# A change to a kernel

A Trainium2 kernel in raw Bass. Each change is traced through the code before it is run; then its result is given, and at the end why.

## The inputs

From the reference program:

~~~python
kernel_name = 'mk_gnn_ffn_d1_gnn_r32_b0f516'
~~~

The reference program's inputs, by name, type and shape:

~~~text
x: float32 [3125, 256]
src: int32 [53125]
dst: int32 [53125]
L0_gnn_Wq: float32 [256, 256]
L0_gnn_bq: float32 [256]
L0_gnn_Wk: float32 [256, 256]
L0_gnn_bk: float32 [256]
L0_gnn_Wv: float32 [256, 256]
L0_gnn_bv: float32 [256]
L0_gnn_Wskip: float32 [256, 256]
L0_gnn_bskip: float32 [256]
L0_gnn_ln1_g: float32 [256]
L0_gnn_ln1_b: float32 [256]
L0_gnn_W1: float32 [256, 1024]
L0_gnn_b1: float32 [1024]
L0_gnn_W2: float32 [1024, 256]
L0_gnn_b2: float32 [256]
L0_gnn_ln2_g: float32 [256]
L0_gnn_ln2_b: float32 [256]
L0_ffn_Wr: float32 [256, 8]
L0_ffn_br: float32 [8]
L0_ffn_W1: float32 [8, 256, 256]
L0_ffn_b1: float32 [8, 256]
L0_ffn_g1: float32 [8, 256]
L0_ffn_be1: float32 [8, 256]
L0_ffn_m1: float32 [8, 256]
L0_ffn_v1: float32 [8, 256]
L0_ffn_W2: float32 [8, 256, 256]
L0_ffn_b2: float32 [8, 256]
L0_ffn_g2: float32 [8, 256]
L0_ffn_be2: float32 [8, 256]
L0_ffn_m2: float32 [8, 256]
L0_ffn_v2: float32 [8, 256]
L0_ffn_Wo: float32 [8, 256, 256]
L0_ffn_bo: float32 [8, 256]
~~~

## The kernel

This version passes the check below. Parts that the changes do not touch are left out, as marked.

~~~python
from contextlib import ExitStack
import concourse.bass as bass
from concourse import mybir
F32 = mybir.dt.float32
BF16 = mybir.dt.bfloat16
F32R = mybir.dt.float32r
I32 = mybir.dt.int32
ALU = mybir.AluOpType
ACT = mybir.ActivationFunctionType
AX = mybir.AxisListType
P = 128
N, HID, E = 3125, 256, 53125
H, D = 4, 64
FF = 4 * HID
NB, BP = 25, 128
# ... lines 16 to 19 left out
LT = 2
TL = LT * P
TILES = (E + TL - 1) // TL
TG, TP = 2, TILES // 2
STEPS = TILES + NB - 1
CP = 8
C = STEPS // CP
SG, SP_ = 2, STEPS // 2
W = LT * CP
CR = 4
RING = CR * CP
R = H * W
# ... lines 32 to 35 left out
FAR = 8192.0
PV_LAG = CP + 6
# ... lines 38 to 45 stand in the diff
NC = len(CH)
NPT = NC * FC
# ... lines 48 to 68 left out
SCALE = float(D) ** -0.5
def held(eng, turn):
    eng.sem_inc(turn, 1)
def project(nc, ctx, io, keep):
    c = ExitStack()
    with c:
        def sb(name, shape, dt=F32):
            return c.enter_context(nc.sbuf_tensor(name, shape, dt))
        def pb(name, shape):
            return c.enter_context(nc.psum_tensor(name, shape, F32))
# ... lines 79 to 85 stand in the diff
        bqf = sb("bqf", [P, 2 * HID])
        st = sb("st", [BP, NB, 6])
# ... lines 88 to 92 left out
        dint = sb("dint", [TP, TG, TL], I32)
        sint = sb("sint", [TP, TG, TL], I32)
        pint = sb("pint", [TP, 1], I32)
        pf = sb("pf", [TP, TG, 1])
        ne = sb("ne", [TP, TG, TL])
        rec = sb("rec", [TP, TG, 3 * TL])
        io25 = sb("io25", [TP, NB], I32)
        io25f = sb("io25f", [TP, NB])
        before = sb("before", [TP, TG, NB])
        ioS = sb("ioS", [NB, STEPS], I32)
        ioSf = sb("ioSf", [NB, STEPS])
        ioG = sb("ioG", [SP_, SG], I32)
        ioGf = sb("ioGf", [SP_, SG])
        first = sb("first", [NB, 1])
        begun = sb("begun", [NB, STEPS])
        bs = sb("bs", [SP_, SG])
        bm = sb("bm", [SP_, SG])
# ... lines 110 to 115 stand in the diff
        v1 = sb("v1", [P, LT * STEPS])
        v2 = sb("v2", [P, LT * STEPS])
        iop = sb("iop", [P, 1], I32)
        iof = sb("iof", [P, P], I32)
        psKV = [pb(f"psKV{b}", [P, 512]) for b in range(3)]
        psT = [pb(f"psT{b}", [P, 512]) for b in range(2)]
        psX = [pb(f"psX{b}", [P, 512]) for b in range(3)]
# ... lines 123 to 126 left out
        s_drel = keep["s_drel"] = sem("s_drel")
        s_init, s_iota, s_const, s_pad = sem("s_init"), sem("s_iota"), sem("s_const"), sem("s_pad")
        s_st, s_mv, s_ve, s_rs = sem("s_st"), sem("s_mv"), sem("s_ve"), sem("s_rs")
        s_xn, s_tr, s_xt, s_pr, s_row = sem("s_xn"), sem("s_tr"), sem("s_xt"), sem("s_pr"), sem("s_row")
        s_vf, s_vs = sem("s_vf"), sem("s_vs")
# ... lines 132 to 137 stand in the diff
        acc, wqs, bqs, onesr = keep["acc"], keep["wqs"], keep["bqs"], keep["onesr"]
        x_v = io["x"][0:FULL * BP].rearrange("(t p) d -> p t d", p=BP)
# ... lines 140 to 146 stand in the diff
        def by_step(row):
            return row.rearrange("p (s l) -> p l s", l=LT)
# ... lines 149 to 155 stand in the diff
            def piece(k):
                a, b = XP[k]
# ... lines 158 to 185 left out
            for t in range(NB):
                store(t)
# ... lines 188 to 196 stand in the diff
            nc.gpsimd.iota(iof[:, :], pattern=[[1, P]], base=0, channel_multiplier=0).then_inc(s_iota, 1)
            nc.gpsimd.memset(dint[:, 1, :], int(FAR)).then_inc(s_init, 1)
# ... lines 199 to 204 left out
            nc.gpsimd.iota(ioS[:, :], pattern=[[1, STEPS]], base=0, channel_multiplier=0).then_inc(s_iota, 1)
            nc.gpsimd.iota(ioG[:, :], pattern=[[SP_, SG]], base=0, channel_multiplier=1).then_inc(s_iota, 1)
# ... lines 207 to 223 left out
            for g in range(SG):
                nc.gpsimd.indirect_dma_start(
                    out=grec[:, g, :], out_offset=None, in_=io["rec"],
# ... lines 227 to 232 stand in the diff
            pool.wait_ge(s_vs, 2)
            nc.gpsimd.tensor_tensor(vf[:, :, :], vf[:, :, :], mhv[:, :, :], ALU.pow)
        @block.scalar
        def _(act):
            act.dma_start(wkv[:, :, 0:HID], io["L0_gnn_Wk"].rearrange("(k p) n -> p k n", p=P)).then_inc(s_wkv, 16)
            act.dma_start(wkv[:, :, HID:2 * HID], io["L0_gnn_Wv"].rearrange("(k p) n -> p k n", p=P)).then_inc(s_wkv, 16)
            act.dma_start(bkv[:, 0:HID], io["L0_gnn_bk"].partition_broadcast(BP)).then_inc(s_bkv, 16)
            act.dma_start(bkv[:, HID:2 * HID], io["L0_gnn_bv"].partition_broadcast(BP)).then_inc(s_bkv, 16)
# ... lines 241 to 243 left out
            for t in range(NB):
                part(t)
                if t == 3:
# ... lines 247 to 251 left out
                    for r in (0, 32):
                        act.dma_start(bqf[r:r + 1, 0:HID], io["L0_gnn_bq"].partition_broadcast(1)).then_inc(s_bqs, 16)
                        act.dma_start(bqf[r:r + 1, HID:2 * HID], io["L0_gnn_bskip"].partition_broadcast(1)).then_inc(s_bqs, 16)
# ... lines 255 to 267 left out
        def _(pe):
# ... lines 269 to 286 left out
            for t in range(NB):
# ... lines 288 to 296 left out
                if t == AT_TILES:
# ... lines 298 to 301 left out
                    nc.tensor.matmul(psX[2][0:1, 0:STEPS], ones[0:NB, 0:1], begun[:, :], start=True, stop=True).then_inc(s_tabpe, 1)
# ... lines 303 to 322 left out
        def _(dve):
            dve.wait_ge(s_iota, 2)
            nc.vector.tensor_copy(iotaP[:, :], iop[:, :]).then_inc(s_const, 1)
            nc.vector.tensor_copy(iotaF[:, :], iof[:, :]).then_inc(s_const, 1)
            nc.vector.memset(ones[:, :], 1.0).then_inc(s_const, 1)
            dve.wait_ge(s_const, 3)
            nc.vector.tensor_scalar(ident[:, :], iotaF[:, :], iotaP[:, 0:1], None, ALU.is_equal).then_inc(s_const, 1)
# ... lines 330 to 338 left out
            def norm(t):
# ... lines 340 to 344 left out
                nc.vector.tensor_scalar(xn[:, t % 4, :], xs[:, t, :], mv[:, t, 0:1], rs[:, t:t + 1],
                                        ALU.subtract, ALU.mult).then_inc(s_xn, 1)
# ... lines 347 to 355 left out
            def records():
                dve.wait_ge(s_ed, 128)
                nc.vector.tensor_copy(rec[:, :, 0:TL], sint[:, :, :]).then_inc(s_made, 1)
                nc.vector.tensor_copy(rec[:, :, TL:2 * TL], dint[:, :, :]).then_inc(s_made, 1)
                nc.vector.tensor_copy(pf[:, 0, :], pint[:, :]).then_inc(s_ne, 1)
                nc.vector.tensor_copy(pf[:, 1, :], dint[:, 0, TL - 1:TL]).then_inc(s_ne, 1)
# ... lines 362 to 365 left out
                nc.vector.tensor_tensor(ne[:, :, 1:TL], rec[:, :, TL + 1:2 * TL], rec[:, :, TL:2 * TL - 1], ALU.not_equal).then_inc(s_ne, 1)
                nc.vector.tensor_tensor(ne[:, :, 0:1], rec[:, :, TL:TL + 1], pf[:, :, :], ALU.not_equal).then_inc(s_ne, 1)
                dve.wait_ge(s_const, 5)
                nc.vector.tensor_tensor(before[:, :, :], io25f[:, :].unsqueeze(1).broadcast_to([TP, TG, NB]),
                                        rec[:, :, 2 * TL - 1:2 * TL].broadcast_to([TP, TG, NB]), ALU.is_gt).then_inc(s_before, 1)
                dve.wait_ge(s_ne, 4)
                nc.vector.tensor_scalar(rec[:, :, 2 * TL:3 * TL], ne[:, :, :], NEG, None, ALU.mult).then_inc(s_made, 1)
                nc.vector.tensor_copy(ioSf[:, :], ioS[:, :]).then_inc(s_const, 1)
                nc.vector.tensor_copy(ioGf[:, :], ioG[:, :]).then_inc(s_const, 1)
            def firsts():
                dve.wait_ge(s_tabpe, 1)
                dve.wait_ge(s_const, 7)
                nc.vector.tensor_tensor(first[:, :], psX[0][0:NB, 0:1], iotaP[0:NB, :], ALU.add).then_inc(s_begun, 1)
                dve.wait_ge(s_begun, 1)
                nc.vector.tensor_scalar(begun[:, :], ioSf[:, :], first[:, 0:1], None, ALU.is_ge).then_inc(s_begun, 1)
            def tiles():
                dve.wait_ge(s_tabpe, 2)
                nc.vector.tensor_scalar(bs[:, :], psX[1][0:SP_, 0:SG], -1.0, None, ALU.add).then_inc(s_tile, 1)
                nc.vector.tensor_scalar(keep["brow"][:, :], psX[2][0:1, 0:STEPS], -1.0, None, ALU.add)
                dve.wait_ge(s_tile, 1)
                nc.vector.tensor_tensor(tidx[:, :], ioGf[:, :], bs[:, :], ALU.subtract).then_inc(s_tile, 1)
                nc.vector.tensor_scalar(bm[:, :], bs[:, :], -float(BP), None, ALU.mult).then_inc(s_tile, 1)
                nc.vector.memset(n0row[:, :], NEG)
                nc.vector.memset(one[:, :], 1.0)
            def query_rows():
# ... lines 391 to 398 left out
                nc.vector.tensor_tensor(bqs[32:33, :], bqf[32:33, :], bqs[32:33, :], ALU.subtract)
            def relative():
# ... lines 401 to 414 stand in the diff
                dve.wait_ge(s_tabpe, 3)
                nc.vector.tensor_copy(by_step(keep["dstR"][:, :]), as_made(psX[1], P)).then_inc(s_dstR, 1)
                nc.vector.tensor_scalar(by_step(v1[:, :]), as_made(psX[1], P), 0.0, NEG, ALU.is_lt, ALU.mult).then_inc(s_dstR, 1)
                nc.vector.tensor_scalar(by_step(v2[:, :]), as_made(psX[1], P), BP - 1.0, NEG, ALU.is_gt, ALU.mult).then_inc(s_dstR, 1)
            def ends():
                dve.wait_ge(s_tabpe, 4)
                dve.wait_ge(s_edge, 2)
                nc.vector.tensor_copy(by_step(n0row[:, 0:LT * STEPS]), as_made(psX[1], 1)).then_inc(s_edge, 1)
# ... lines 423 to 425 left out
            nxt = n0row[:, 1:LT * STEPS + 1].rearrange("p (c w) -> p c w", w=W)
            pasts = pbrow[:, :].rearrange("p (c w) -> p c w", w=W)
# ... lines 428 to 468 left out
def attend(nc, ctx, io, keep):
    c = ExitStack()
    with c:
        def sb(name, shape, dt=F32):
            return c.enter_context(nc.sbuf_tensor(name, shape, dt))
        def pb(name, shape):
            return c.enter_context(nc.psum_tensor(name, shape, F32))
        def sem(name):
            return ctx.enter_context(nc.semaphore(name))
        ident, iotaF, iotaP, one = keep["ident"], keep["iotaF"], keep["iotaP"], keep["one"]
        q3, acc, brow = keep["q3"], keep["acc"], keep["brow"]
        wqs, bqs, onesr = keep["wqs"], keep["bqs"], keep["onesr"]
        s_kvo, s_drel = keep["s_kvo"], keep["s_drel"]
        dstR, valN = keep["dstR"], keep["valN"]
        ring = sb("ring", [P, W, CR + 1, HALFW])
# ... lines 484 to 489 stand in the diff
        alpha = sb("alpha", [P, 2, H, W])
        alm = sb("alm", [P, H, W])
        dif = sb("dif", [P, H, W])
# ... lines 493 to 499 left out
        carry = sb("carry", [1, H, W + 1])
        back = sb("back", [1, H, W + 1])
        iv = sb("iv", [1, H, W])
        inh = sb("inh", [1, H, W])
# ... lines 504 to 506 left out
        fac = sb("fac", [BP, H])
        qst = sb("qst", [BP, 2, 2 * HID])
# ... lines 509 to 514 stand in the diff
        s_set = sem("s_set")
# ... lines 516 to 522 stand in the diff
        s_pvd = sem("s_pv_dve")
        s_pv, s_oh, s_ohp, s_agg, s_acc = sem("s_pv"), sem("s_oh"), sem("s_oh_pool"), sem("s_agg"), sem("s_acc")
        s_qp, s_qhi, s_qr1, s_qmid, s_qlo = sem("s_qp"), sem("s_qhi"), sem("s_qr1"), sem("s_qmid"), sem("s_qlo")
        s_qres, s_zero = sem("s_qres"), sem("s_zero")
        s_reso = [sem(f"s_reso{b}") for b in range(2)]
# ... lines 528 to 534 stand in the diff
                at(place // RING, place % RING, place < RING)
        def live(i, j, fresh, lag=0):
            return 0 <= RING * i + j - lag < STEPS
        def staged(i, j, fresh):
            return live(i, j - j % CP, fresh, CP)
        def onehot(b, k):
            if b < STEPS - NO:
# ... lines 542 to 547 stand in the diff
        def _(sp):
            def fetch(cc, par, fresh):
# ... lines 550 to 561 stand in the diff
                store(t)
            fetch(2, 0, False)
# ... lines 564 to 569 left out
            sp.dma_start(wqs[:, :, :].rearrange("p k (t d) -> p (k t) d", d=HID)[:, 0:CH[0], :], res_v[:, 0:CH[0], :]).then_inc(s_res, 16)
            sp.dma_start(keep["gf"][:, :, :].rearrange("p (k q) n -> p k (q n)", k=KC),
                         io["L0_gnn_W1"].rearrange("(k p) n -> p k n", p=P)).then_inc(s_w1, 16)
            for n, a in (("g1b", "ln1_g"), ("be1", "ln1_b")):
                sp.dma_start(keep[n][:, :], io["L0_gnn_" + a].partition_broadcast(BP)).then_inc(s_row, 16)
            sp.dma_start(keep["b2f"][0:2, :], io["L0_gnn_b2"].partition_broadcast(2)).then_inc(s_row, 16)
            sp.dma_start(keep["b1r"][:, :], io["L0_gnn_b1"].rearrange("(c p) -> c p", p=P)).then_inc(s_row, 16)
            sp.dma_start(io["roots"].rearrange("l (q b) -> q l b", b=16), keep["vf"][:, :, :]).then_inc(s_hvd, 16)
            for cc in range(CR, C):
                fetch(cc, cc % 2, False)
            for b in range(2):
                sp.wait_ge(s_reso[b], 16 * len(range(b, NB, 2)))
        @block.gpsimd
        def _(pool):
            def at(i, j, fresh):
                if not live(i, j, fresh):
                    return
                step = RING * i + j
# ... lines 588 to 590 left out
                if not (fresh and j < CP):
                    pool.wait_ge(s_prod, step - CP + 1)
                if not (fresh and j < RING - CP):
                    pool.wait_ge(s_agg, step - (RING - CP) + 1)
# ... lines 595 to 601 left out
            for b in range(LATE, STEPS - NO):
                pool.wait_ge(s_agg, b - NO + 1)
                for k in range(LT):
                    last = nc.gpsimd.tensor_scalar(onehot(b, k), iotaF[:, 0:BP], dstR[:, LT * b + k:LT * b + k + 1],
                                                   None, ALU.is_equal)
                last.then_inc(s_ohp, 1)
        @block.scalar
        def _(act):
            def project_out(t):
# ... lines 611 to 614 left out
                nc.scalar.activation(qst[:, t % 2, :], psA[t % NA][:, :], ACT.Copy).then_inc(s_qres, 1)
                act.wait_ge(s_qres, t + 1)
                nc.scalar.activation(q3[:, 0, t, :], qst[:, t % 2, 0:HID], ACT.Copy).then_inc(s_qhi, 1)
                nc.scalar.activation(acc[:, t, 0:HID].rearrange("p (k n) -> p k n", k=KC),
                                     iotaF[:, :].unsqueeze(1).broadcast_to([P, KC, P]), ACT.Copy, scale=0.0).then_inc(s_zero, 1)
                act.wait_ge(s_qr1, t + 1)
                nc.scalar.activation(q3[:, 1, t, :], qst[:, t % 2, 0:HID], ACT.Copy).then_inc(s_qmid, 1)
# ... lines 622 to 632 stand in the diff
                    if jj == 0:
                        if m == 0:
# ... lines 635 to 641 left out
                    if jj == 6:
# ... lines 643 to 645 left out
                        out = ring[:, :, (j // CP - 1) % CR, :].rearrange("p w (h e) -> p h w e", h=H)[:, :, :, D]
                        nc.scalar.activation(out, dif[:, :, :], ACT.Exp, scale=SCALE).then_inc(s_exp, 1)
                if live(i, j, fresh, PV_LAG):
# ... lines 649 to 657 left out
        def blocks(engine, first):
            n = min(CP, STEPS - first)
            _, got = nc.values_load_multi_w_load_instructions(
                brow[0:1, first:first + n], engines=[engine], min_val=0, max_val=NB - 1,
                skip_runtime_bounds_check_because="a step's block is a count of block borders, made on the chip between 0 and NB - 1")
            return got
        @block.tensor
        def _(pe):
            held = {}
# ... lines 667 to 673 stand in the diff
                    pe.wait_ge(s_prod, step - NQ + 1)
                if jj == 0:
                    held[0] = blocks(mybir.EngineType.PE, step)
                blk = held[0][jj]
# ... lines 678 to 684 stand in the diff
            def marks(m):
                pe.wait_ge(s_stc, m + 1)
                nc.tensor.transpose(psM[0:R, P:2 * P], stc[:, m % 2, :, :].rearrange("p h w -> p (h w)"), ident[:, :])
            def rest(i, j, fresh):
                m = CR * i + j // CP - 1
                jj = j % CP if staged(i, j, fresh) else None
                if live(i, j, fresh, SUM_LAG):
                    b = RING * i + j - SUM_LAG
                    sj = (j - SUM_LAG) % RING
                    pe.wait_ge(s_pv, b + 1)
                    if b >= STEPS - PV_LAG:
                        pe.wait_ge(s_pvd, b - (STEPS - PV_LAG) + 1)
                    if b < LATE:
                        pe.wait_ge(s_oh, b + 1)
                    elif b < STEPS - NO:
                        pe.wait_ge(s_ohp, b - LATE + 1)
                    else:
                        pe.wait_ge(s_oh, LATE + (b - (STEPS - NO)) // 2 + 1)
                    if fresh and j == SUM_LAG:
                        pe.wait_ge(s_qres, NB)
                    if not (fresh and j < SUM_LAG + NA):
                        pe.wait_ge(s_acc, b - NA + 1)
# ... lines 707 to 717 left out
                if jj == 1:
                    pe.wait_ge(s_mv, NV * m + V_F1)
                    nc.tensor.matmul(tails[:, :, 1:W + 1], F1[:, P - 1:P], ident[0:R, 0:R], start=True, stop=True).then_inc(s_mp, 1)
# ... lines 721 to 724 left out
                if jj == 3:
                    pe.wait_ge(s_mv, NV * m + V_B1)
                    nc.tensor.matmul(heads[:, :, 0:W], B1[:, 0:1], ident[0:R, 0:R], start=True, stop=True).then_inc(s_mp, 1)
                if jj == 4:
# ... lines 729 to 731 left out
                if jj == 5:
                    pe.wait_ge(s_mv, NV * m + V_G)
                    nc.tensor.transpose(psM[:, GM:GM + R], Gm[:, :], ident[0:R, 0:R]).then_inc(s_mp, 1)
                if jj == 6:
# ... lines 736 to 740 left out
            def project(t):
                if t >= NA:
                    pe.wait_ge(s_qres, t - NA + 1)
# ... lines 744 to 759 stand in the diff
                    rest(i - 1, RING - 1, False)
            walk(at)
        @block.vector
        def _(dve):
            held = {}
# ... lines 765 to 775 stand in the diff
                nc.vector.tensor_tensor(qst[:, t % 2, 0:HID], qst[:, t % 2, 0:HID], q3[:, 0, t, :], ALU.subtract).then_inc(s_qr1, 1)
            def lowest(t):
                dve.wait_ge(s_qmid, t + 1)
                nc.vector.tensor_tensor(q3[:, 2, t, :], qst[:, t % 2, 0:HID], q3[:, 1, t, :], ALU.subtract).then_inc(s_qlo, 1)
# ... lines 780 to 789 stand in the diff
                mv, mp = NV * m, NT * m
                at = (j % CP, part)
                def seen(n):
                    dve.wait_ge(s_mv, mv + n)
                if at == (0, 0):
                    dve.wait_ge(s_alpha, CP * m + CP)
                    nc.vector.tensor_tensor(alm[:, :, :], alpha[:, mpar, :, :],
                                            valN[:, bass.ds(W * m, W)].unsqueeze(1).broadcast_to([P, H, W]), ALU.add).then_inc(s_mv, 1)
# ... lines 798 to 808 left out
                if at == (2, 2):
                    seen(V_CARRY)
                    nc.vector.tensor_copy(inh[:, :, :], carry[:, :, 0:W]).then_inc(s_mv, 1)
# ... lines 812 to 828 left out
                if at == (4, 2):
                    seen(V_BACK)
                    nc.vector.tensor_tensor(iv[:, :, :], back[:, :, 1:W + 1],
                                            keep["nxt"][:, bass.ds(m, 1), :].broadcast_to([1, H, W]), ALU.add).then_inc(s_mv, 1)
                    nc.vector.tensor_tensor(fd[:, :], tails[:, :, 0], back[:, :, 0], ALU.subtract).then_inc(s_mv, 1)
                if at == (5, 0):
                    seen(V_FD)
                    nc.vector.tensor_scalar(fm[:, :], fd[:, :], 0.0, None, ALU.min).then_inc(s_mv, 1)
                    nc.vector.tensor_scalar(oh0[:, :], iotaF[0:1, 0:BP], dstR[0:1, bass.ds(W * m, 1)], None,
                                            ALU.is_equal).then_inc(s_mv, 1)
                    dve.wait_ge(s_mp, mp + T_IV)
                    nc.vector.tensor_copy(tails[:, :, 0], carry[:, :, W]).then_inc(s_mv, 1)
# ... lines 841 to 845 left out
                if at == (6, 0):
                    dve.wait_ge(s_mp, mp + T_OUT)
                    nc.vector.tensor_tensor(dif[:, :, :], alm[:, :, :], psM[:, GM:GM + R].rearrange("p (h w) -> p h w", h=H),
                                            ALU.subtract).then_inc(s_mv, 1)
                if at == (7, 0):
                    dve.wait_ge(s_mp, mp + T_FAC)
                    at_noh = (j // CP - 1) % CR
                    nc.vector.tensor_scalar(fac[:, :], psM[0:BP, FAC:FAC + H], noh[:, at_noh:at_noh + 1], None,
                                            ALU.add).then_inc(s_mv, 1)
            def at(i, j, fresh):
                step = RING * i + j
                cc, q, jj = CR * i + j // CP, j // CP, j % CP
                now = staged(i, j, fresh)
                if live(i, j, fresh, ADD_LAG):
                    b = step - ADD_LAG
                    blk = held[0][b % CP]
                if live(i, j, fresh):
                    dve.wait_ge(s_kv[jj], 16 * LT * (cc + 1))
                    dve.wait_ge(s_qe, step + 1)
# ... lines 865 to 871 stand in the diff
                if shared(i, j) and live(i, j, fresh, PV_LAG):
                    bp = step - PV_LAG
                    sp_ = (j - PV_LAG) % RING
                    dve.wait_ge(s_exp, bp // CP + 1)
                    row = ring[:, LT * (sp_ % CP) + 1, sp_ // CP, :].rearrange("p (h e) -> p h e", h=H)
                    nc.vector.tensor_tensor(row[:, :, 0:D], row[:, :, 0:D], row[:, :, D:HW_].broadcast_to([P, H, D]),
                                            ALU.mult).then_inc(s_pvd, 1)
                if live(i, j, fresh, SUM_LAG - 1) and not shared(i, j):
                    bo = step - SUM_LAG + 1
                    sj = (j - SUM_LAG + 1) % RING
                    if not (fresh and j < SUM_LAG - 1 + NO):
                        dve.wait_ge(s_agg, bo - NO + 1)
                    nc.vector.tensor_tensor(oh[:, sj % NO, :, :], iotaF[:, 0:BP].unsqueeze(1).broadcast_to([P, LT, BP]),
                                            dstR[:, bass.ds(LT * bo, LT)].unsqueeze(2).broadcast_to([P, LT, BP]),
# ... lines 886 to 893 stand in the diff
                    if not (fresh and j < ADD_LAG + 1):
                        dve.wait_ge(s_acc, b)
                    if sj % CP == 0:
                        dve.wait_ge(s_resc, CR * i + (j - ADD_LAG) // CP + 1)
                    row = acc[:, bass.ds(blk, 1), :].rearrange("p a d -> p (a d)")
                    nc.vector.tensor_tensor(row, row, psA[sj % NA][0:BP, 0:HALFW], ALU.add).then_inc(s_acc, 1)
                if now:
                    maximum(i, j, 2)
                if live(i, j, fresh):
                    dve.wait_ge(s_prod, step + 1)
                    nc.vector.tensor_reduce(alpha[:, q % 2, :, LT * jj:LT * jj + LT].rearrange("p h w -> p w h"),
                                            prod[:, j % 2, :].rearrange("p (k h d) -> p k h d", k=LT, h=H), AX.X, ALU.add
                                            ).then_inc(s_alpha, 1)
                if 0 <= step - (STEPS + 1) < NO // 2:
                    n = step - (STEPS + 1)
                    t = LT * (STEPS - NO + 2 * n)
                    dve.wait_ge(s_alpha, STEPS)
                    nc.vector.tensor_tensor(prod[:, n, :].rearrange("p (k n) -> p k n", n=BP),
                                            iotaF[:, 0:BP].unsqueeze(1).broadcast_to([P, 2 * LT, BP]),
                                            dstR[:, t:t + 2 * LT].unsqueeze(2).broadcast_to([P, 2 * LT, BP]),
                                            ALU.is_equal).then_inc(s_oh, 1)
# ... lines 915 to 918 left out
                if (j - ADD_LAG + 1) % CP == 0 and live(i, j, fresh, ADD_LAG - 1):
# ... lines 920 to 929 left out
                    nc.vector.tensor_tensor(row, row, fac[:, :].unsqueeze(2).broadcast_to([BP, H, HW_]), ALU.mult).then_inc(s_resc, 1)
            walk(at)
def tail(nc, ctx, io, keep):
    c = ExitStack()
    with c:
        def sb(name, shape, dt=F32):
            return c.enter_context(nc.sbuf_tensor(name, shape, dt))
        def pb(name, shape):
            return c.enter_context(nc.psum_tensor(name, shape, F32))
        def sem(name):
            return ctx.enter_context(nc.semaphore(name))
        ident, iotaF, iotaP, acc, scT = keep["ident"], keep["iotaF"], keep["iotaP"], keep["acc"], keep["scT"]
# ... lines 942 to 991 left out
        s_w1, s_row, s_hvd, s_res = keep["s_w1"], keep["s_row"], keep["s_hvd"], keep["s_res"]
# ... lines 993 to 1041 left out
        F_USES = [("F", p, 0) for p in range(NPT)] + [("L1", 0, m) for m in range(KC)]
# ... lines 1043 to 1070 left out
        def _(sp):
            def residual(g):
                if g >= 2:
                    sp.wait_ge(s_yr, g)
                sp.dma_start(res[:, 0:size(g), :], res_v[:, blocks(g), :]).then_inc(s_res, 16)
# ... lines 1076 to 1094 left out
            for t, a in ((g2b, "ln2_g"), (be2, "ln2_b")):
                sp.dma_start(t[:, :], io["L0_gnn_" + a].partition_broadcast(BP)).then_inc(s_row2, 16)
# ... lines 1097 to 1101 left out
            sp.dma_start(br[:, :], io["L0_ffn_br"].partition_broadcast(BP)).then_inc(s_wr, 16)
# ... lines 1103 to 1123 left out
        def _(pool):
# ... lines 1125 to 1128 left out
            def columns(kind, g, k):
# ... lines 1130 to 1133 left out
                nc.gpsimd.tensor_tensor(low, tf[:, n % 2, 0:cols(g)], high, ALU.subtract).then_inc(s_tl, 1)
            def gelu_low(p):
                g = p // FC
                pool.wait_ge(s_ev, p + 1)
                nc.gpsimd.tensor_tensor(gTl[:, p % 4, 0:cols(g)], gf[:, p % 4, 0:cols(g)], gTh[:, p % 4, 0:cols(g)],
                                        ALU.subtract).then_inc(s_gl, 1)
# ... lines 1140 to 1194 left out
        def _(act):
# ... lines 1196 to 1212 left out
            def slot_free(n):
                if n >= 4:
                    kind, i, m = F_USES[n - 4]
# ... lines 1216 to 1227 left out
            def hidden(layer, i):
                e, g = i // NC, i % NC
                for m in range(KC):
# ... lines 1231 to 1235 left out
                    bias, scale = scT[:, 2 * layer - 1, col:col + 1], scT[:, 2 * layer - 2, col:col + 1]
# ... lines 1237 to 1472 left out
        def _(dve):
# ... lines 1474 to 1560 left out
            def shift(g):
# ... lines 1562 to 1565 left out
                nc.vector.scalar_tensor_tensor(out=nm[:, 0:n], in0=mv[:, 2, 0:n, 0], scalar=-1.0, in1=rs[:, 2, 0:n],
                                               op0=ALU.mult, op1=ALU.mult).then_inc(s_nm, 1)
# ... lines 1568 to 1575 left out
            def softmax_in(part, a, b):
# ... lines 1577 to 1580 left out
                nc.vector.tensor_tensor(lg[:, a:b, :], lg[:, a:b, :], mx[:, a:b].unsqueeze(2).broadcast_to([BP, b - a, NE]),
                                        ALU.subtract).then_inc(s_lg, 1)
            def softmax_out(part, a, b):
# ... lines 1584 to 1588 left out
                nc.vector.tensor_tensor(wt[:, a:b, :], lg[:, a:b, :], mx[:, a:b].unsqueeze(2).broadcast_to([BP, b - a, NE]),
                                        ALU.mult).then_inc(s_wt, 1)
# ... lines 1591 to 1611 left out
            def bias_added(g):
                dve.wait_ge(s_ob, before(g, o_at["bias", g, 0]) + 1)
# ... lines 1614 to 1619 left out
            def across(g):
# ... lines 1621 to 1624 left out
                nc.vector.tensor_tensor(wTl[:, g % 2, 0:w], psT[0:NE, 0:w], wTh[:, g % 2, 0:w], ALU.subtract).then_inc(s_pd, 1)
# ... lines 1626 to 1634 left out
            def w1_low(a, q):
                at = slice(q % 2 * CW, (q % 2 + 1) * CW)
                dve.wait_ge(s_wh, a + 1)
                nc.vector.tensor_tensor(w1l[:, q // 2, at], gf[:, q, :], w1h[:, q // 2, at], ALU.subtract).then_inc(s_wd, 1)
# ... lines 1639 to 1650 left out
            nc.vector.tensor_scalar(row0[:, :], iotaP[:, 0:1], -1.0, 1.0, ALU.mult, ALU.add).then_inc(s_b2, 1)
            dve.wait_ge(s_b2, 2)
            nc.vector.tensor_tensor(b2f[:, :], b2f[:, :], b2a[:, :], ALU.subtract).then_inc(s_b2, 1)
            dve.wait_ge(s_b2, 3)
            nc.vector.tensor_scalar(b2a[:, :], b2a[:, :], row0[:, 0:1], None, ALU.mult).then_inc(s_b2, 1)
# ... lines 1656 to 1661 left out
            for q in range(4):
                dve.wait_ge(s_wh, 5 + q)
                nc.vector.tensor_tensor(w2l[:, 2 * q:2 * q + 2, :], we[:, q, :].rearrange("p (m n) -> p m n", m=2),
                                        w2h[:, 2 * q:2 * q + 2, :], ALU.subtract).then_inc(s_wd, 1)
            for g in range(NC):
# ... lines 1667 to 1679 left out
                if g == 1:
                    dve.wait_ge(s_prm, 128)
                    dve.wait_ge(s_hvl, 16)
                    for l in range(2):
                        nc.vector.tensor_tensor(sc[:, 2 * l, :], prm[:, 4 * l + 1, :], hv[:, l, :], ALU.mult).then_inc(s_sc, 1)
                        nc.vector.tensor_tensor(tmp[:, l, :], prm[:, 4 * l, :], prm[:, 4 * l + 3, :], ALU.subtract).then_inc(s_sc, 1)
                    dve.wait_ge(s_sc, 4)
                    for l in range(2):
                        nc.vector.tensor_tensor(tmp[:, l, :], tmp[:, l, :], sc[:, 2 * l, :], ALU.mult).then_inc(s_tm, 1)
# ... lines 1689 to 1695 left out
                    nc.vector.tensor_tensor(wrs[:, :, NE:2 * NE], wr[:, :, :], wrs[:, :, 0:NE], ALU.subtract).then_inc(s_wrs, 1)
                    nc.vector.tensor_tensor(bol[:, :], bo[:, :], boh[:, :], ALU.subtract).then_inc(s_wrs, 1)
# ... lines 1698 to 1730 left out
def build(nc, io):
    io = dict(io)
    io["kv"] = nc.dram_tensor("kv_rows", [NPAD, KVW], F32, kind="Internal").ap()
# ... lines 1734 to 1740 stand in the diff
            keep[name] = stack.enter_context(nc.sbuf_tensor("k_" + name, shape, dt))
        sb(ctx, "ident", [P, P])
        sb(ctx, "iotaF", [P, P])
        sb(ctx, "iotaP", [P, 1])
        sb(ctx, "one", [1, 1])
        sb(ctx, "ones", [P, 1])
        sb(ctx, "scT", [P, 4, NP])
        sb(ctx, "gf", [P, 4, CW])
        sb(ctx, "g1b", [BP, HID])
        sb(ctx, "be1", [BP, HID])
        sb(ctx, "b1r", [FC, P])
        sb(ctx, "b2f", [P, HID])
        sb(ctx, "vf", [P, 2, 16])
        sb(ctx, "mhv", [P, 2, 16])
        with ExitStack() as summed:
            sb(summed, "acc", [BP, NB, HALFW])
            with ExitStack() as graph:
                sb(graph, "q3", [BP, 3, NB, HID], BF16)
                sb(graph, "wqs", [P, KC, 2 * HID])
                sb(graph, "bqs", [P, 2 * HID], F32R)
                sb(graph, "onesr", [P, P], F32R)
                sb(graph, "brow", [1, STEPS], I32)
                sb(graph, "srcI", [P, LT * STEPS], I32)
                for n in ("dstR", "startN", "valN"):
                    sb(graph, n, [P, LT * STEPS])
                for n in ("fwd", "bwd"):
                    sb(graph, n, [1, C, H, W + 1], BF16)
                sb(graph, "nxt", [1, C, W], BF16)
                project(nc, ctx, io, keep)
                attend(nc, ctx, io, keep)
            tail(nc, ctx, io, keep)
# ... lines 1772 to 1774 left out
def kernel(**inputs):
# ... lines 1776 to 1780 left out
    arrays, io = {}, {}
    for name in _INS:
        a = _np.ascontiguousarray(inputs[name])
        arrays[f"in_{name}"] = a
        io[name] = nc.dram_tensor(f"in_{name}", a.shape, _mybir.dt.from_np(a.dtype), kind="ExternalInput").ap()
    io["out"] = nc.dram_tensor("out_0", (N, HID), _mybir.dt.float32, kind="ExternalOutput").ap()
# ... lines 1787 to 1789 left out
~~~

## The check

Each version is built for the chip and then run in the instruction-level simulator with its race detector on. The run must end, and the outputs must be finite and agree with the reference within bounds. A version can fail by a data race, a semaphore race, a deadlock, NaN or inf, wrong values, a read of memory that it has not written, or a refusal by the build. The simulator fills memory that was never written with NaN and refuses most reads of bytes that still belong to an earlier tile. The race detector takes semaphore waits and drains, with what follows from them, as order. Queue order serves between TensorE's matmuls and transposes, except in the row-tile case below; on another engine it does not order a compute instruction's write after an earlier compute instruction's read, whatever the distance. It also counts as data races, when nothing orders them, two engines on one PSUM bank and 32-partition quadrant, reads included; two matmuls from different row tiles of one tiling mode into one bank and quadrant; and two Pool instructions in which different Q7 cores both read or both write the same 16 partitions, the cores being counted from each operand's start partition. A wait on an engine's compute instruction covers its earlier compute instructions. Most reads of SBUF or PSUM bytes last written under another tensor's name are refused, padding included.

## Change 1, to the kernel above

~~~diff
--- before.py
+++ after.py
@@ -38,8 +38,8 @@
 SUM_LAG = CP + 8
 ADD_LAG = SUM_LAG + 1
 LATE = STEPS - SUM_LAG + 1
-NQ, NA, NO = 5, 2, 4
-AHEAD = 3
+NQ, NA, NO = 4, 2, 4
+NW = W * P // 512
 FC = FF // P
 CW = 4 * BP
 CH = [3, 4, 4, 4, 4, 3, 3]
@@ -79,7 +79,7 @@
         def sem(name):
             return ctx.enter_context(nc.semaphore(name))
         kvst = sb("kvst", [BP, KVB, KVW])
-        drelb = sb("drelb", [SP_, SG, TL], BF16)
+        drelb = sb("drelb", [SP_, 3, SG, TL], BF16)
         xs = sb("xs", [BP, NB, HID])
         wkv = sb("wkv", [P, KC, 2 * HID])
         bkv = sb("bkv", [BP, 2 * HID])
@@ -110,6 +110,7 @@
         tidx = sb("tidx", [SP_, SG], I32)
         grec = sb("grec", [SP_, SG, 3 * TL])
         drel = sb("drel", [SP_, SG, TL])
+        square = sb("square", [SP_, SG, TL])
         mins = sb("mins", [SP_, 3, LT, SG])
         n0row = sb("n0row", [1, LT * STEPS + 1])
         pbrow = sb("pbrow", [1, LT * STEPS])
@@ -132,6 +133,7 @@
         vf, mhv = keep["vf"], keep["mhv"]
         s_ne, s_made, s_before, s_begun = sem("s_ne"), sem("s_made"), sem("s_before"), sem("s_begun")
         s_tabpe, s_tile, s_rel, s_mins = sem("s_tabpe"), sem("s_tile"), sem("s_rel"), sem("s_mins")
+        s_square = sem("s_square")
         s_srcI, s_dstR, s_edge = sem("s_srcI"), sem("s_dstR"), sem("s_edge")
         ident, iotaF, iotaP, one = keep["ident"], keep["iotaF"], keep["iotaP"], keep["one"]
         ones = keep["ones"]
@@ -140,7 +142,7 @@
         x_r = io["x"][FULL * BP:N]
         kv_v = io["kv"].rearrange("(t p) d -> p t d", p=BP)
         rec_v = io["rec"].rearrange("(p g) d -> p g d", g=TG)
-        drel_v = io["drel"].rearrange("(g p) d -> p g d", p=SP_)
+        drel_v = io["drel"].rearrange("t (g p) d -> p t g d", p=SP_)
         dst, src = io["dst"], io["src"]
         PART = TG * TL
         LAST = (TP - 1) * PART
@@ -149,7 +151,7 @@
         def as_made(ps, n):
             return ps[0:n, 0:LT * STEPS].rearrange("p (l s) -> p l s", l=LT)
         AT_COUNT, AT_TILES, AT_TABLES, AT_ROWS = 4, 6, 15, 17
-        AT_RECORDS, AT_FIRSTS, AT_INDEX, AT_RELATIVE, AT_PLACES, AT_ENDS = 2, 5, 7, 13, 16, 18
+        AT_RECORDS, AT_FIRSTS, AT_INDEX, AT_RELATIVE, AT_PLACES, AT_ENDS, AT_SQUARES = 2, 5, 7, 13, 16, 18, 20
         block = c.enter_context(nc.Block())
         @block.sync
         def _(sp):
@@ -188,9 +190,11 @@
                 if t == AT_RECORDS:
                     sp.wait_ge(s_made, 3)
                     sp.dma_start(rec_v, rec[:, :, :]).then_inc(s_rec, 16)
-                if t == AT_RELATIVE:
+                if t == AT_SQUARES:
                     sp.wait_ge(s_rel, 3)
-                    sp.dma_start(drel_v, drelb[:, :, :]).then_inc(s_drel, 16)
+                    sp.wait_ge(s_square, 3)
+                    for k in range(3):
+                        sp.dma_start(drel_v[:, k, :, :], drelb[:, k, :, :]).then_inc(s_drel, 16)
         @block.gpsimd
         def _(pool):
             nc.gpsimd.iota(iop[:, :], pattern=[[0, 1]], base=0, channel_multiplier=1).then_inc(s_iota, 1)
@@ -227,6 +231,12 @@
                     in_offset=bass.IndirectOffsetOnAxis(ap=tidx[:, g:g + 1], axis=0)).then_inc(s_grec, 16)
             roots(5)
             roots(6)
+            pool.wait_ge(s_rel, 3)
+            nc.gpsimd.tensor_tensor(square[:, :, :], drelb[:, 0, :, :], drelb[:, 0, :, :], ALU.mult).then_inc(s_square, 1)
+            pool.wait_ge(s_square, 1)
+            nc.gpsimd.tensor_copy(drelb[:, 1, :, :], square[:, :, :]).then_inc(s_square, 1)
+            pool.wait_ge(s_square, 2)
+            nc.gpsimd.tensor_tensor(drelb[:, 2, :, :], square[:, :, :], drelb[:, 1, :, :], ALU.subtract).then_inc(s_square, 1)
             nc.gpsimd.memset(mhv[:, :, :], -0.5).then_inc(s_vs, 1)
             pool.wait_ge(s_vf, 32)
             nc.gpsimd.tensor_scalar(vf[:, :, :], vf[:, :, :], BN_EPS, None, ALU.add).then_inc(s_vs, 1)
@@ -401,14 +411,15 @@
                 dve.wait_ge(s_grec, 16 * SG)
                 dve.wait_ge(s_tile, 3)
                 for g in range(SG):
-                    nc.vector.tensor_scalar(drel[:, g, :], grec[:, g, TL:2 * TL], bm[:, g:g + 1], None, ALU.add).then_inc(s_rel, 1)
+                    nc.vector.tensor_scalar(drel[:, g, :], grec[:, g, TL:2 * TL], bm[:, g:g + 1], -1.0,
+                                            ALU.add, ALU.max).then_inc(s_rel, 1)
                 for l in range(LT):
                     at = 2 * TL + l * P
                     nc.vector.tensor_reduce(mins[:, 0, l, :], grec[:, :, at:at + P], AX.X, ALU.min).then_inc(s_mins, 1)
                     nc.vector.tensor_reduce(mins[:, 1, l, :], grec[:, :, at + 1:at + P], AX.X, ALU.min).then_inc(s_mins, 1)
                     nc.vector.tensor_copy(mins[:, 2, l, :], grec[:, :, at]).then_inc(s_mins, 1)
                 dve.wait_ge(s_rel, 2)
-                nc.vector.tensor_copy(drelb[:, :, :], drel[:, :, :]).then_inc(s_rel, 1)
+                nc.vector.tensor_scalar(drelb[:, 0, :, :], drel[:, :, :], float(BP), None, ALU.min).then_inc(s_rel, 1)
                 nc.vector.memset(keep["fwd"][:, :, :, 0:1], NEG).then_inc(s_edge, 1)
                 nc.vector.memset(keep["bwd"][:, :, :, 0:1], NEG).then_inc(s_edge, 1)
             def places():
@@ -484,6 +495,8 @@
         stc = sb("stc", [P, 2, H, W])
         ohT = [sb(f"ohT{b}", [BP, W * P], BF16) for b in range(2)]
         noh = sb("noh", [BP, CR])
+        coef = sb("coef", [3, BP], BF16)
+        lift = sb("lift", [BP, 1])
         oh = sb("oh", [P, NO, LT, BP])
         oh0 = sb("oh0", [1, BP])
         prod = sb("prod", [P, 2, LT * HID])
@@ -509,6 +522,7 @@
         psQ = [pb(f"psQ{b}", [P, 512]) for b in range(NQ)]
         psA = [pb(f"psA{b}", [P, 512]) for b in range(NA)]
         psM = pb("psM", [P, 512])
+        psB = pb("psB", [P, 512])
         GM, TAILS, CIN, FAC, HEADS, BIN = 264, 328, 396, 400, 404, 472
         tails = psM[0:1, TAILS:TAILS + H * (W + 1)].rearrange("p (h w) -> p h w", h=H)
         heads = psM[0:1, HEADS:HEADS + H * (W + 1)].rearrange("p (h w) -> p h w", h=H)
@@ -516,7 +530,7 @@
         s_stc = sem("s_stc")
         s_kv = [sem(f"s_kv{k}") for k in range(CP)]
         s_bc = [sem(f"s_bc{b}") for b in range(2)]
-        s_oht, s_noh = sem("s_oht"), sem("s_noh")
+        s_dist, s_oht, s_noh = sem("s_dist"), sem("s_oht"), sem("s_noh")
         s_qe, s_prod, s_alpha = sem("s_qe"), sem("s_prod"), sem("s_alpha")
         s_mv, s_mp = sem("s_maxv"), sem("s_maxp")
         s_nrow, s_exp, s_fx, s_resc = sem("s_nrow"), sem("s_exp"), sem("s_fx"), sem("s_rescaled")
@@ -528,7 +542,7 @@
         s_w1, s_row, s_hvd, s_res = sem("t_w1"), sem("t_row"), sem("t_hvd"), sem("t_res")
         keep.update(s_w1=s_w1, s_row=s_row, s_hvd=s_hvd, s_res=s_res)
         res_v = io["res"].rearrange("(t p) d -> p t d", p=BP)
-        drel_row = io["drel"].rearrange("s l -> (s l)")
+        drel_rows = io["drel"].rearrange("t s l -> t (s l)")
         block = c.enter_context(nc.Block())
         def walk(at):
             for place in range(STEPS + ADD_LAG):
@@ -542,6 +556,8 @@
                 return oh[:, b % RING % NO, k, :]
             n = b - (STEPS - NO)
             return prod[:, n // 2, (n % 2) * LT * BP + k * BP:(n % 2) * LT * BP + (k + 1) * BP]
+        def building(i, j):
+            return RING * i + j + CP < STEPS and 2 <= j % CP < 2 + NW
         def shared(i, j):
             return RING * i + j >= STEPS
         @block.sync
@@ -550,12 +566,11 @@
                 if not fresh:
                     sp.wait_ge(s_qe, CP * (cc - 1))
                     sp.wait_ge(s_noh, cc - 1)
-                sp.dma_start(ohT[par][:, :], drel_row[bass.ds(cc * (W * P), W * P)].partition_broadcast(BP)
-                             ).then_inc(s_bc[par], 16)
+                sp.dma_start(ohT[par][0:3, :], drel_rows[:, cc * (W * P):(cc + 1) * (W * P)]).then_inc(s_bc[par], 16)
             def store(t):
                 sp.wait_ge(s_qres, t + 1)
                 sp.dma_start(res_v[:, t, :], qst[:, t % 2, HID:2 * HID]).then_inc(s_reso[t % 2], 16)
-            sp.wait_ge(s_drel, 16)
+            sp.wait_ge(s_drel, 48)
             fetch(0, 0, True)
             fetch(1, 1, True)
             for t in range(QEARLY + CP):
@@ -622,11 +637,19 @@
             def starts(m, par):
                 nc.scalar.activation(stc[:, par, :, :], keep["startN"][:, bass.ds(W * m, W)].unsqueeze(1).broadcast_to([P, H, W]),
                                      ACT.Copy).then_inc(s_stc, 1)
+            def mark(cc, w):
+                act.wait_ge(s_dist, NW * cc + w + 1)
+                nc.scalar.activation(ohT[cc % 2][:, w * 512:(w + 1) * 512], psB[:, :], ACT.Relu, bias=lift[:, 0:1]).then_inc(s_oht, 1)
+            act.wait_ge(s_set, 7)
             for t in range(QEARLY):
                 project_out(t)
+                if 3 <= t < 3 + NW:
+                    mark(0, t - 3)
             def at(i, j, fresh):
                 if fresh and QEARLY + j < NB:
                     project_out(QEARLY + j)
+                if building(i, j):
+                    mark(CR * i + j // CP + 1, j % CP - 2)
                 m = CR * i + j // CP - 1
                 jj = j % CP
                 if staged(i, j, fresh):
@@ -667,7 +690,7 @@
             def expand(i, j, fresh):
                 step, cc, par, jj = RING * i + j, CR * i + j // CP, j // CP % 2, j % CP
                 if jj == 0:
-                    pe.wait_ge(s_oht, cc + 1)
+                    pe.wait_ge(s_oht, NW * (cc + 1))
                 if fresh and j < NB:
                     pe.wait_ge(s_qlo, j + 1)
                 if not (fresh and j < NQ):
@@ -678,7 +701,7 @@
                 for k in range(LT):
                     w = LT * jj + k
                     for part in range(3):
-                        last = nc.tensor.matmul(psQ[step % NQ][:, k * HID:(k + 1) * HID], ohT[par][:, w * P:(w + 1) * P],
+                        last = nc.tensor.matmul(psQ[j % NQ][:, k * HID:(k + 1) * HID], ohT[par][:, w * P:(w + 1) * P],
                                                 q3[:, part, bass.ds(blk, 1), :].rearrange("p a d -> p (a d)"),
                                                 start=(part == 0), stop=(part == 2))
                 last.then_inc(s_qe, 1)
@@ -744,16 +767,24 @@
                 for k in range(KC):
                     nc.tensor.matmul(psA[t % NA][:, :], acc[:, t, k * P:(k + 1) * P], wqs[:, k, :], start=(k == 0), stop=False)
                 nc.tensor.matmul(psA[t % NA][:, :], onesr[:, :], bqs[:, :], start=False, stop=True).then_inc(s_qp, 1)
+            def distance(cc, w):
+                if w == 0:
+                    pe.wait_ge(s_bc[cc % 2], 16 * (cc // 2 + 1))
+                if cc > 0 or w > 0:
+                    pe.wait_ge(s_oht, NW * cc + w)
+                nc.tensor.matmul(psB[:, :], coef[:, :], ohT[cc % 2][0:3, w * 512:(w + 1) * 512], start=True, stop=True).then_inc(s_dist, 1)
+            pe.wait_ge(s_set, 5)
             for t in range(QEARLY):
                 project(t)
-            for n in range(AHEAD):
-                expand(0, n, True)
+                if 3 <= t < 3 + NW:
+                    distance(0, t - 3)
             def at(i, j, fresh):
-                ahead = RING * i + j + AHEAD
-                if ahead < STEPS:
-                    expand(ahead // RING, ahead % RING, ahead < RING)
+                if live(i, j, fresh):
+                    expand(i, j, fresh)
                 if fresh and QEARLY + j < NB:
                     project(QEARLY + j)
+                if building(i, j):
+                    distance(CR * i + j // CP + 1, j % CP - 2)
                 if j > 0:
                     rest(i, j - 1, fresh)
                 elif not fresh:
@@ -765,11 +796,14 @@
             nc.vector.memset(psM[0:R, 2 * P:2 * P + 1], 0.0).then_inc(s_set, 1)
             nc.vector.memset(tails, NEG).then_inc(s_set, 1)
             nc.vector.memset(heads, NEG).then_inc(s_set, 1)
-            dve.wait_ge(s_set, 3)
-            def build(turn, cc, q):
-                dve.wait_ge(s_bc[q % 2], 16 * turn + 16)
-                nc.vector.tensor_scalar(ohT[q % 2][:, :], ohT[q % 2][:, :], iotaP[0:BP, 0:1], None, ALU.is_equal).then_inc(s_oht, 1)
-                dve.wait_ge(s_oht, cc + 1)
+            nc.vector.memset(coef[:, :], -1.0).then_inc(s_set, 1)
+            dve.wait_ge(s_set, 4)
+            nc.vector.tensor_scalar(coef[0:1, :], iotaF[0:1, 0:BP], 2.0, None, ALU.mult).then_inc(s_set, 1)
+            nc.vector.tensor_tensor(lift[:, :], iotaP[0:BP, :], iotaP[0:BP, :], ALU.mult).then_inc(s_set, 1)
+            dve.wait_ge(s_set, 6)
+            nc.vector.tensor_scalar(lift[:, :], lift[:, :], -1.0, 1.0, ALU.mult, ALU.add).then_inc(s_set, 1)
+            def build(cc, q):
+                dve.wait_ge(s_oht, NW * cc + 1)
                 nc.vector.tensor_scalar(noh[:, q:q + 1], ohT[q % 2][:, 0:1], -1.0, 1.0, ALU.mult, ALU.add).then_inc(s_noh, 1)
             def remainder(t):
                 dve.wait_ge(s_qhi, t + 1)
@@ -780,10 +814,10 @@
             remainder(0)
             remainder(1)
             lowest(0)
-            build(0, 0, 0)
             for t in range(2, QEARLY):
                 remainder(t)
                 lowest(t - 1)
+            build(0, 0)
             def maximum(i, j, part):
                 m = CR * i + j // CP - 1
                 mpar = (j // CP - 1) % 2
@@ -865,7 +899,7 @@
                     if not (fresh and j < 2):
                         dve.wait_ge(s_alpha, step - 1)
                     nc.vector.tensor_tensor(prod[:, j % 2, :].rearrange("p (k d) -> p k d", k=LT),
-                                            psQ[step % NQ][:, :].rearrange("p (k d) -> p k d", k=LT),
+                                            psQ[j % NQ][:, :].rearrange("p (k d) -> p k d", k=LT),
                                             ring[:, LT * jj:LT * jj + LT, q + 1, 0:HID], ALU.mult).then_inc(s_prod, 1)
                 if now:
                     maximum(i, j, 0)
@@ -886,8 +920,8 @@
                                             ALU.is_equal).then_inc(s_oh, 1)
                 if now:
                     maximum(i, j, 1)
-                if jj == 1 and live(i, j, fresh, -CP):
-                    build(2 * i + (q + 1) // 2, cc + 1, (q + 1) % CR)
+                if jj == 6 and live(i, j, fresh, -CP):
+                    build(cc + 1, (q + 1) % CR)
                 if live(i, j, fresh, ADD_LAG):
                     sj = (j - ADD_LAG) % RING
                     dve.wait_ge(s_agg, b + 1)
@@ -1734,7 +1768,7 @@
     io["roots"] = nc.dram_tensor("variance_roots", [2, NE * HID], F32, kind="Internal").ap()
     io["res"] = nc.dram_tensor("residual", [NPAD, HID], F32, kind="Internal").ap()
     io["rec"] = nc.dram_tensor("tile_records", [TILES, 3 * TL], F32, kind="Internal").ap()
-    io["drel"] = nc.dram_tensor("step_destinations", [STEPS, TL], BF16, kind="Internal").ap()
+    io["drel"] = nc.dram_tensor("step_destinations", [3, STEPS, TL], BF16, kind="Internal").ap()
     with ExitStack() as ctx:
         keep = {}
         def sb(stack, name, shape, dt=F32):
~~~

### Trace

1. Hunks in order.
 - Constants: NQ 5 to 4, `AHEAD` removed, `NW = W * P // 512` = 16·128/512 = 4.
 - project: `drelb` gains a plane index of 3; new `square` and `s_square`; `drel_v` gets `t`; `AT_SQUARES` = 20.
 - SP: three DMAs on `s_drel`, moved from t = 13 to t = 20.
 - Pool: three square instructions before `mhv`.
 - DVE `relative`: clamps at -1, then at 128.
 - attend: new `coef`, `lift`, bank `psB`, `s_dist`; `drel_rows`, `building`; the fetch fills only `ohT[par][0:3]`; `s_drel` wait 48.
 - ACT: `mark`. PE: `expand` waits `NW * (cc + 1)`, `psQ[j % NQ]`, `distance`, no lookahead. DVE: seven `s_set` increments, shorter `build`, moved to jj 6. build(): `drel` becomes [3, STEPS, TL].

2. Sizes: TILES = 208, STEPS = 232, C = 29, SP_ = 116. 232·256 = 59392 = 29·2048, so slice `cc*(W*P):(cc+1)*(W*P)` ends exactly at the row end for cc = 28. `drel_v[:, k, :, :]` and `drelb[:, k, :, :]` are both [116, 2, 256].

3. Arithmetic. `coef` holds 2p in row 0 and -1 in rows 1 and 2. `psB` = 2px - hi - lo, and `lift` = 1 - p², so the Relu sees 1 - (p - x)². At x = p it gives 1; at any other integer it gives 0 or less. Could a clamped x hit a real p? x = -1 with p = 0 gives 0; x = 128 with p = 127 gives 0. Is bf16 exact? 2p ≤ 254 is even, so seven bits; x lies in -1..128; x² ≤ 16384 leaves a remainder after eight leading bits that is at most seven bits. All exact, and fp32 sums stay small.

4. Does the clamp of `drel` harm `dstR`, `v1` or `v2`? If their transposed source is `drel` (those lines are left out), -1 still satisfies `is_lt` 0, and the upper clamp is written only to `drelb[:, 0]`. One-hot comparisons against 0..127 do not change.

5. Pool squares. `pool.wait_ge(s_rel, 3)` follows the DVE write of plane 0; waits `s_square` 1 and 2 order `square` and plane 1; SP waits 3. All start at partition 0, so each core keeps its partitions. Operands are SBUF. Does the wait for `s_rel` block something DVE needs before `relative`? The gathers that feed `s_grec` are issued above it; below are only `mhv` and `vf`. SP at t = 20 is later than the relative work at 13, so no cycle shows.

6. `s_drel`: three DMAs share one semaphore, but the wait is for the whole 48, which the Trainium skill's DMA page says is the value at which all data has landed. The SP fetch therefore reads complete rows. A separate question: `drelb` lies where attend's first buffer `ring` may be allocated; what makes Pool's gathers follow the DMA reads of `drelb`? The lines with Pool's opening waits, and the end of project, are left out. Nothing printed settles it, so it remains a risk.

7. `s_set`: `psM` memset 1, `tails` 2, `heads` 3, `coef` 4; wait 4; `coef[0:1]` 5, `lift` 6; wait 6; `lift` 7. PE waits 5 before reading `coef`, ACT waits 7 before reading `lift`. One engine increments, and only with compute instructions, so the values name fixed instructions.

8. First trips. SP fetches chunk 0, `s_bc[0]` = 16. PE at t = 3 issues `distance(0, 0)`, s_dist 1; ACT at t = 3 waits 1, writes columns 0..511 on all partitions, s_oht 1. PE at t = 4 waits s_oht 1 before rewriting `psB`, and so on to 4. ACT overwrites rows 0..2 only after the matmul that read them has completed. Is QEARLY at least 7? Its definition is left out, but rest at j = 16 waits `s_qres` NB and is issued in PE step 17, after `project(QEARLY + 17)`. Unless QEARLY + 17 ≥ 24 the passing version itself would stop there, so QEARLY ≥ 7.

9. Middle trip, chunk 10 built during chunk 9. Fetch(10) waits `s_qe` 72 and `s_noh` 9: expands of chunk 8 are done and `build(8)` has read its column. `distance(10, 0)` at step 74 waits `s_bc[0]` ≥ 96, the sixth even fetch. Marks occupy steps 74..77 and reach s_oht 44; `expand` at step 80 waits 44. `build(10)` at step 78 waits 41, met by the mark at 74. Last: `building` holds while step + 8 < 232, so chunk 28 is built at steps 218..221 and no fetch is missing.

10. Deadlock through the lost lookahead? PE at(j) issues expand(j) before rest(j-1), so DVE at(j) can pass `s_qe` j+1 while rest(j-1) awaits it. `distance` at j awaits the mark at the head of ACT at(j-1), which follows ACT at(j-2); PE rest(j-2) was issued in PE at(j-1). `project(QEARLY + j)` precedes `distance` on PE just as `project_out` precedes `mark` on ACT. Printed dependencies close no loop; some ACT and DVE waits are left out.

11. PSUM: 4 + 2 + 1 + 1 = 8 banks. `psB` has PE as only writer and ACT as only reader, alternated by `s_dist` and `s_oht`. `j % 4` equals `step % 4` since 32 is a multiple of 4, and `s_prod` step - 3 frees each bank. The matmul's bf16 operands have K = 3, both from partition 0, and 512 fp32 columns fill one bank. A ScalarE read of PSUM with a [128,1] bias is legal by the skill's ScalarE page.

12. `noh`: `build` reads `ohT[:, 0:1]` after mark w = 0, which covers all partitions. Its slot is read at (7, 0) one chunk later and rewritten four chunks on, with DVE waits between.

13. Space in attend: if HALFW is 260, the visible tensors come to about 208,600 bytes against about 212,800, and left-out lines add more, so the total cannot be formed. The addition is only 260 bytes. Project gains 4 KiB but lacks `ring`.

14. No certain fault appears. The riskiest new access is ACT overwriting the rows the matmul reads, closed by `act.wait_ge(s_dist, NW * cc + w + 1)`. Open risks are the unseen order between the later `drelb` DMAs and `ring`, then space. The forecast is a pass.

Verdict before the run: it passes the check (chance of passing: 73 in 100).

### Result

The version failed with a semaphore race.

~~~text
SemaphoreRace: SP (I-19603) increments semaphore 186:t_res from 16 to 32 and is not ordered after DVE (I-26104)'s wait for it >= 16, which can be met by SP (I-889) (incremented it to 16) and also by this update: on hardware the wait may pass after either.
~~~

## Trying a fix

No step found this. SP's I-889 takes `t_res` to 16: likely attend's load into `wqs`. SP's I-19603, likely tail's `residual(1)`, takes it to 32. DVE's I-26104 waits for 16. `residual` waits on `s_yr` only from g = 2, and issue order on SP does not order completions. Before, each later fetch was a 128-partition broadcast, likely over all sixteen rings; SP's waits on `s_qe` and `s_noh` then implied the earlier load's completion. The change's line `sp.dma_start(ohT[par][0:3, :], ...)` moves three rows and reaches few rings, so that proof is gone. SP must hold a completed 16 before a later increment. A wait at attend's end supplies it without touching the fetch. `s_w1`, likewise handed to tail, likely leaned on the same proof, so it gets one too.

~~~diff
--- before.py
+++ after.py
@@ -593,4 +593,6 @@
             for cc in range(CR, C):
                 fetch(cc, cc % 2, False)
+            sp.wait_ge(s_res, 16)
+            sp.wait_ge(s_w1, 16)
             for b in range(2):
                 sp.wait_ge(s_reso[b], 16 * len(range(b, NB, 2)))
~~~

After SP's wait for 16, its increment to 32 follows the increment that DVE's wait counted, so that race closes. Both awaited loads are issued earlier on SP, so no cycle arises. A left-out second increment of `s_w1` in attend would make its count of 16 ambiguous, though one load fills `gf`. The larger risk is another semaphore or buffer that leaned on the wide broadcast and that this message hid. Chance of passing: 77 in 100.

The patched version passed the check.

The run confirms the repair of the reported race, not the `s_w1` wait, which no run tested alone; the patched version was not run on a chip. The patch cures the fault but adds order: SP also stays in attend until the W1 load lands. That a later `s_w1` increment needs this is a guess at left-out lines. "SP must hold a completed 16" is too strong: an increment ordered after DVE's wait is also safe.

## Why change 1 failed

By the Trainium skill's DMA page, each engine's semaphore write lands only after that engine's earlier writes, across queues, and k, at most 16, must divide the slowest non-size-1 dim of both sides. The old fetch had k = 16, like the `wqs` load. `fetch(6)` waits `s_noh` 5, so chunk 4's fetch, and with it that load, had landed. With k = 3 the other 13 engines stay open, and on a chip the wait could pass on mixed increments over stale rows (improbable, not run).

The trace in hindsight. No step visited `s_res`. Step 1 recorded that the fetch fills only `ohT[par][0:3]`, and step 9 checked its `s_bc` count, 96 for chunk 10, only as proof that the fetch's own three rows had landed. It was assumed that a narrower DMA changes nothing beyond its own bytes.

The printed code showed otherwise. The `wqs` load with `.then_inc(s_res, 16)` stands a few loads before `for cc in range(CR, C)`, and in that loop of 25 fetches the waits, from `fetch(6)` on, rest on the loop's own earlier fetches. The tail prints `if g >= 2: sp.wait_ge(s_yr, g)` ahead of another `.then_inc(s_res, 16)`. Working out k for 3 rows against 128 would have exposed the lost order.

Step 6 applied the full-count rule to `s_drel` correctly but did not carry it to `s_res`, which also counts several DMAs. Step 14 therefore listed the wrong open risks. Its open question about `drelb` and `ring` was no fault the check found; the patched version keeps those lines. The counts in steps 8 and 9 hold on recount.

To carry over. When a change alters the slowest dim of either side of a DMA issued from SP or ACT, recompute its engine count k. If k falls, list the earlier DMAs whose completion was known only through it. Check first those whose semaphore a later DMA increments again.
